# A change to a kernel

A Trainium2 kernel in raw Bass. Each change is traced through the code before it is run; then its result is given, and at the end why.

## The inputs

From the reference program:

~~~python
kernel_name = 'mk_sandwich_d1_jaxref_r2_2c6d74'
_drawn_inputs = setup_inputs
def setup_inputs(seed: int=0):
    np.random.seed(seed)
    _w = jnp.asarray
    def _L0_attn_setup():
        import jax, jax.numpy as jnp
        import numpy as np
        NUM_HEADS = 16
        key = jax.random.key(seed)
        ks = jax.random.split(key, 9)
        B, S, D = (2, 1024, 1024)
        scale = 1.0 / np.sqrt(D).astype(np.float32)
        x = jax.random.normal(ks[0], (B, S, D), jnp.float32)
        wq = jax.random.normal(ks[1], (D, D), jnp.float32) * scale
        wk = jax.random.normal(ks[2], (D, D), jnp.float32) * scale
        wv = jax.random.normal(ks[3], (D, D), jnp.float32) * scale
        wo = jax.random.normal(ks[4], (D, D), jnp.float32) * scale
        bq = jax.random.normal(ks[5], (D,), jnp.float32) * 0.02
        bk = jax.random.normal(ks[6], (D,), jnp.float32) * 0.02
        bv = jax.random.normal(ks[7], (D,), jnp.float32) * 0.02
        bo = jax.random.normal(ks[8], (D,), jnp.float32) * 0.02
        return {'x': x, 'wq': wq, 'bq': bq, 'wk': wk, 'bk': bk, 'wv': wv, 'bv': bv, 'wo': wo, 'bo': bo}
    _L0_attn_in = _L0_attn_setup()
    def _L0_ffn_setup():
        import jax, jax.numpy as jnp
        import numpy as np
        B, T, D = (4, 512, 1024)
        N, S, H = (8, 8, 8)
        ETA = 1.0
        key = jax.random.key(seed)
        ks = jax.random.split(key, 9)
        return {'x': jax.random.normal(ks[0], (B, T, D), jnp.float32), 'select_weight': jax.random.normal(ks[1], (N, D, S), jnp.float32) / D, 'select_mean_diff': jax.random.normal(ks[2], (N, D), jnp.float32) / D, 'imp_center': jax.random.normal(ks[3], (N,), jnp.float32), 'imp_slope': jax.random.normal(ks[4], (N,), jnp.float32) * 5.0, 'lora_update': jax.random.normal(ks[5], (N, D, H), jnp.float32) * 0.02, 'lora_degen': jax.random.normal(ks[6], (N, D, H), jnp.float32) * 0.02, 'bias_w': jax.random.normal(ks[7], (N, D), jnp.float32) * 0.02, 'debias_w': jax.random.normal(ks[8], (N, D), jnp.float32) * 0.02}
    _L0_ffn_in = _L0_ffn_setup()
    _d = {'L0_attn_x': _L0_attn_in['x'], 'L0_attn_wq': _L0_attn_in['wq'], 'L0_attn_bq': _L0_attn_in['bq'], 'L0_attn_wk': _L0_attn_in['wk'], 'L0_attn_bk': _L0_attn_in['bk'], 'L0_attn_wv': _L0_attn_in['wv'], 'L0_attn_bv': _L0_attn_in['bv'], 'L0_attn_wo': _L0_attn_in['wo'], 'L0_attn_bo': _L0_attn_in['bo'], 'L0_ffn_select_weight': _L0_ffn_in['select_weight'], 'L0_ffn_select_mean_diff': _L0_ffn_in['select_mean_diff'], 'L0_ffn_imp_center': _L0_ffn_in['imp_center'], 'L0_ffn_imp_slope': _L0_ffn_in['imp_slope'], 'L0_ffn_lora_update': _L0_ffn_in['lora_update'], 'L0_ffn_lora_degen': _L0_ffn_in['lora_degen'], 'L0_ffn_bias_w': _L0_ffn_in['bias_w'], 'L0_ffn_debias_w': _L0_ffn_in['debias_w']}
    _x0 = _d['L0_attn_x']
    _d['L0_attn_x'] = jax.random.normal(jax.random.fold_in(jax.random.key(seed), 1), (2, 2048, 1024), dtype=_x0.dtype)
    del _x0
    return _d
def setup_inputs(seed=0):
    import zlib
    import numpy as np
    out = dict(_drawn_inputs(seed))
    spreads = {}
    factors = {'L0_attn_bq': 4.513, 'L0_attn_bk': 8.0, 'L0_ffn_debias_w': 5.239}
    for name, (base, spread) in spreads.items():
        noise = np.random.default_rng([zlib.crc32(name.encode()), seed]).standard_normal(out[name].shape)
        drawn = base * np.exp(spread * noise) if base else spread * noise
        out[name] = jnp.asarray(drawn.astype(out[name].dtype))
    for name, factor in factors.items():
        out[name] = (out[name] * factor).astype(out[name].dtype)
    return out
~~~

## The kernel

This version passes the check below. Parts that the changes do not touch are left out, as marked.

~~~python
import math
from collections import namedtuple
from contextlib import ExitStack
import concourse.bass as bass
from concourse import mybir
ALU = mybir.AluOpType
ACT = mybir.ActivationFunctionType
F32 = mybir.dt.float32
F16 = mybir.dt.float16
AX_X = mybir.AxisListType.X
P = 128
B, S, D, H = 2, 2048, 1024, 16
HD = D // H
BH = B * H
KT = D // P
# ... lines 16 to 21 left out
X_SCALE, W_SCALE, QKV_SCALE, P_SCALE = 2.0 ** 4, 2.0 ** 8, 2.0 ** 3, 2.0 ** 8
LOG_P_SCALE = math.log(P_SCALE)
PROJ_UNSCALE = QKV_SCALE / (X_SCALE * W_SCALE)
SOFTMAX_SCALE = HD ** -0.5 / QKV_SCALE ** 2
OUT_UNSCALE = 1.0 / (QKV_SCALE * W_SCALE)
FFN_SCALE = 2.0 ** 12
# ... lines 28 to 31 left out
W_COLS = KT * P + P
# ... lines 33 to 59 left out
P_BLOCKS, HL_BLOCKS, PT_BLOCKS, T_RING = 24, 40, 40, 16
TASK_BLOCKS = [step.blocks for p in range(PAIRS) for step in steps_of(p) for h in range(2)]
def ring(capacity):
    at, before, live, pos = [], [], [], 0
    for n, nb in enumerate(TASK_BLOCKS):
        pos = 0 if pos + nb > capacity else pos
        before.append([m for m in live if at[m] < pos + nb and pos < at[m] + TASK_BLOCKS[m]])
# ... lines 67 to 73 left out
N_UNIT = 12
UNITS = {"start": [(m, c) for c in range(4) for m in "vkq"],
# ... lines 76 to 88 left out
order_of = lambda p: UNITS["start" if p == 0 else KIND.get(p - 1, "mid")]
WHICH = {"q": 0, "k": 1, "v": 2}
# ... lines 91 to 96 left out
units_of = lambda p: min(p + 1, PAIRS - 1)
SPLITS = {"mid": {2: "q", 5: "k", 14: "v"}, "pre": {2: "q", 13: "k", 16: "v"}, "turn": {2: "q", 13: "k", 16: "v"}}
SPLITS["first"] = {1: "v", 4: "q", 7: "k", 14: "v"}
SPLITS["prelast"], SPLITS["last"] = {2: "q"}, {}
last_step = lambda kind, m: max(i for i, (u, part, n) in enumerate(UNIT_AT[kind]) if UNITS[kind][u][0] == m)
assert all(last_step(kind, m) < i for kind in ("mid", "pre", "turn") for i, m in SPLITS[kind].items() if m != "q")
LN_TILES = S // P
NORM_STEPS = {tile: [divmod(7 * tile + i, NSTEP) for i in (2, 4, 6)] for tile in range(LN_TILES)}
def norm_tiles(p, i, part):
    return [tile for tile, at in NORM_STEPS.items() if at[part] == (p, i)]
TURN_CHUNKS = [0, 1, 3, 2]
# ... lines 108 to 114 stand in the diff
LAST_CHUNK = N_UNIT - 3
X_RING = 8
def units_ending(kind, i):
    return [u for u, part, n in UNIT_AT[kind][i:i + 1] if part == n - 1] if i >= 0 else []
def attend_phase(nc, x, w_pairs, mask_in, xn_scratch, o_scratch, arena, fin):
    with ExitStack() as ctx:
        sb = lambda name, shape, dt: ctx.enter_context(nc.sbuf_tensor(name, shape, dt))
        sem = lambda name: ctx.enter_context(nc.semaphore(name))
        xt = arena[:].rearrange("p (l k n) -> p l k n", l=2, k=KT)
        w_raw = sb("w_raw", [P, W_COLS], F32)
        w = fin["w_qkv"]
        bias_cols = sb("bias_cols", [P, 2], F32)
        bv_row = sb("bv_row", [P, P], F32)
        full = [sb(f"full{i}", [P, 512], F32) for i in range(2)]
        nat = [sb(f"nat{i}", [P, 4, S], F16) for i in range(2)]
        v = [sb(f"v{i}", [P, QT, 2, 2, HD + 2], F16) for i in range(2)]
        probs = sb("probs", [P, P_BLOCKS * P], F32)
        hl = sb("hl", [P, 2 * HL_BLOCKS * P], F16)
        pt = sb("pt", [P, 2 * PT_BLOCKS, P], F16)
# ... lines 134 to 142 left out
        o_hl = sb("o_hl", [P, 2, 4, 2, 2 * HD], F16)
# ... lines 144 to 151 left out
        odd_mean = sb("odd_mean", [P, 1], F32)
# ... lines 153 to 162 left out
        x_loaded = [sem(f"x_loaded{i}") for i in range(X_RING + 1)]
        stats_done = sem("stats_done_a")
        moments_done = sem("moments_done_a")
        odd_mean_done = sem("odd_mean_done")
        odd_square_done = sem("odd_square_done")
        first_ps_done = sem("first_ps_done")
        var_done = sem("var_done_a")
        rstd_done = sem("rstd_done_a")
        x_norm_done = sem("x_norm_done")
        xn_hi_done = sem("xn_hi_done")
# ... lines 173 to 178 stand in the diff
        full_done = sem("full_done")
        unit_hi_done = sem("unit_hi_done")
        unit_lo_done = sem("unit_lo_done")
        s_done = sem("s_done")
        mask_done = sem("mask_done")
        max_done = sem("max_done")
        bias_done = sem("bias_done")
        exp_done = sem("exp_done")
        p_hi_done = sem("p_hi_done")
        p_lo_done = sem("p_lo_done")
# ... lines 189 to 207 left out
        ffn_hi_done = sem("ffn_hi_done")
        wo_sum_done = sem("wo_sum_done")
        wo_mean_done = sem("wo_mean_done")
        wo_centered = sem("wo_centered")
        wo_hi_done = sem("wo_hi_done")
        wo_lo_done = sem("wo_lo_done")
        wo_lo_late = sem("wo_lo_late")
        x_view = x.rearrange("(b t p) d -> b t p d", b=B, p=P)
        v_left = v[PAIRS % 2][:].rearrange("p t l h f -> p (t l h f)")
        wo_raw = ([nat[PAIRS % 2][:, k, :].bitcast(F32) for k in range(4)]
# ... lines 218 to 223 stand in the diff
            for p in range(PAIRS):
                body(p, KIND.get(p, "mid"))
        def step_of(p, i, kind):
            if i + LAG < NSTEP:
                return p, i + LAG
            return None if kind == "last" else (p + 1, i + LAG - NSTEP)
        def weight_at(p, m):
            return 3 * p + ({"k": 1, "v": 2, "q": 3} if p else {"v": 1, "k": 2, "q": 3})[m]
        def next_split(p, i):
            p, i = divmod(p * NSTEP + i, NSTEP)
            kind = KIND.get(p, "mid")
            m = SPLITS[kind].get(i) if p >= 0 else None
# ... lines 236 to 239 left out
        def bank_of(p, u):
            return s_ps[S_RING - 1][:, 0:512] if p == 0 and u % 2 and u < LAST_CHUNK else u_ps[:]
        def dst_of(p, m, c, part):
            if m == "v":
                return v[p % 2][:, 4 * c:4 * c + 4, part, :, 0:HD]
            return nat[p % 2][:, 2 * WHICH[m] + part, c * 512:(c + 1) * 512]
# ... lines 246 to 249 left out
        def probs_of(n):
            return probs[:, P_AT[n] * P:(P_AT[n] + TASK_BLOCKS[n]) * P]
# ... lines 252 to 263 left out
            return xt[:, part, :, i * P:(i + 1) * P]
        def first_ps(i):
            return s_ps[i % 2][:].rearrange("p (k n) -> p k n", k=KT)
        def shaped(m, tile):
            return tile[:].rearrange("p (t h f) -> p t h f", t=4, h=2) if m == "v" else tile[:]
        block = ctx.enter_context(nc.Block())
        @block.sync
        def _(sp):
            def load_x(tile, sem_, b, t):
                sp.dma_start(tile, x_view[b, t]).then_inc(sem_, 16)
            def transpose_x(n, i, source):
# ... lines 275 to 280 stand in the diff
                sp.dma_start(w_raw[:], w_pairs[p % HALF_PAIRS, WHICH[m]]).then_inc(w_loaded, 16)
            def transpose_probs(p, i):
                for h in range(2):
                    n = NTASK * p + 2 * i + h
                    read = max([n - T_RING] + PT_BEFORE[n]) + 1
                    if read >= 1:
                        sp.wait_ge(pv_done, read)
                    sp.wait_ge(p_lo_done, n + 1)
                    sp.dma_start_transpose(pt_of(n), hl_of(n, 2)).then_inc(pt_done[n % T_RING], 16)
            def store_rows(p, half):
                sp.wait_ge(o_lo_done, 2 * p + half + 1)
# ... lines 292 to 295 left out
            def body(p, kind):
                for i in range(NSTEP):
                    n = TURN_STEPS.get(kind, {}).get(i)
# ... lines 299 to 303 left out
                    for tile in norm_tiles(*((p, i - 1) if i else (p - 1, NSTEP - 1)), 2):
                        sp.wait_ge(xn_lo_done, LN_TILES + tile + 1)
                        sp.dma_start(xn_scratch[tile], xn[:]).then_inc(xn_stored, 16)
                        if tile + 1 < LN_TILES:
                            load_x(x_in[:], x_loaded[X_RING], 1, tile + 1)
                    if p == 0 and i == 0:
                        load_x(x_in[:], x_loaded[X_RING], 1, 0)
# ... lines 311 to 314 left out
                    if split:
                        target, m = split
                        after = {"q": (target + 1, "k"), "k": (target, "v"), "v": (target, "q")}[m]
                        if after[0] < PAIRS:
                            load_weight(*after)
# ... lines 320 to 326 left out
                    if kind == "last":
                        for k in ([0, 1] if i == 0 else [i + 1] if i < KT - 2 else []):
# ... lines 329 to 332 left out
                            if k == 6:
                                sp.wait_ge(w_lo_done, 3 * PAIRS)
# ... lines 335 to 338 left out
                        for tile, source in fin["row_loads"]:
                            sp.dma_start(tile, source).then_inc(rows_loaded, 16)
                    if kind == "last" and i == KT:
                        sp.wait_ge(wo_lo_done, 1)
                        sp.dma_start(wo_raw[KT - 1], fin["w_view"][KT - 1]).then_inc(wo_loaded[KT - 1], 16)
                    if kind == "last" and KT <= i < KT + 3:
                        for tile, source in fin["loads"][2 * (i - KT):2 * (i - KT + 1)]:
                            sp.dma_start(tile, source).then_inc(fin_loaded, 16)
                    if kind == "last" and i == NSTEP - LAG:
                        fin["load_o"](sp, 1)
                        fin["load_x"](sp, 1)
# ... lines 350 to 369 stand in the diff
                    load_weight(1, "v")
                transpose_probs(0, i)
            pairs(body)
        @block.tensor
        def _(pe):
            def scores(p, i):
                n = NTASK * p + 2 * i
                for t, k0, nb, acc in steps_of(p)[i].parts:
                    pe.wait_ge(unit_lo_done, units_before(p, [("q", t // 4)] + [("k", c) for c in range((k0 + nb + 3) // 4)]))
                if n >= S_RING - 1:
                    pe.wait_ge(exp_done, n + 2 - S_RING)
# ... lines 381 to 406 left out
                for at, (k, acc) in enumerate(blocks):
                    hi, lo = pt_of(n)[:, at, :], pt_of(n)[:, step.blocks + at, :]
                    v_hi, v_lo = (v[p % 2][:, k, part, h, 0:HD + 1] for part in range(2))
                    dst = o_acc[:, acc, h, :]
                    first = step.opens and h == 0 and at == 0
                    last = step.closes and h == 1 and at == step.blocks - 1
                    nc.tensor.matmul(dst, lo, v_hi, start=first, stop=False)
                    nc.tensor.matmul(dst, hi, v_lo, start=False, stop=False)
                    mm = nc.tensor.matmul(dst, hi, v_hi, start=False, stop=last)
                mm.then_inc(pv_done, 1)
            def first_tile(i):
# ... lines 418 to 424 stand in the diff
                    pe.wait_ge(xn_lo_done, i - 1)
                for k in range(KT):
                    last = nc.tensor.transpose(s_ps[i % 2][:, k * P:(k + 1) * P], x_first[i][:, k * P:(k + 1) * P],
                                               fin["ident"][:])
                last.then_inc(first_ps_done, 1)
            def project(p, u, a0, a1):
                m, c = order_of(p)[u]
                bank = bank_of(p, u)
                hi, lo = (w[:, WHICH[m], part, :].rearrange("p (k n) -> p k n", k=KT) for part in range(2))
                if a0 == 0:
                    pe.wait_ge(w_lo_done, weight_at(p, m))
                    if p == HALF_PAIRS:
                        tiles = LN_TILES - PE_TILES + 4 * (TURN_CHUNKS.index(c) + 1)
                        for i in range(4):
                            pe.wait_ge(xt_done[i], 4 * tiles)
                    if p == 0 and m != "v":
                        for i in range(4 * c, 4 * c + 4):
                            first_tile(i)
                    free = N_UNIT * p + u if p >= 1 or u >= LAST_CHUNK else u - 1
                    if free >= 1:
                        pe.wait_ge(full_done, free)
                for a in range(a0, a1):
                    k, toks = (a, slice(c * 512, (c + 1) * 512)) if m != "v" else (
                        a % KT, slice((4 * c + a // KT) * P, (4 * c + a // KT + 1) * P))
                    first, last = a == 0, a == ATOMS[m] - 1
                    if p == 0 and m == "v" and a % KT == 0:
                        first_tile(4 * c + a // KT)
                    if m == "v":
                        dst = bank[:, a // KT * P:(a // KT + 1) * P]
                        nc.tensor.matmul(dst, xt[:, 1, k, toks], hi[:, k, :], start=first, stop=False)
                        nc.tensor.matmul(dst, xt[:, 0, k, toks], lo[:, k, :], start=False, stop=False)
                        mm = nc.tensor.matmul(dst, xt[:, 0, k, toks], hi[:, k, :], start=False, stop=last)
                    else:
                        nc.tensor.matmul(bank, lo[:, k, :], xt[:, 0, k, toks], start=first, stop=False)
                        nc.tensor.matmul(bank, hi[:, k, :], xt[:, 1, k, toks], start=False, stop=False)
                        mm = nc.tensor.matmul(bank, hi[:, k, :], xt[:, 0, k, toks], start=False, stop=last)
                    if last:
                        mm.then_inc(unit_done, 1)
            def body(p, kind):
                for i in range(NSTEP):
                    step = step_of(p, i, kind)
                    if step:
                        scores(*step)
                    for u, part, count in UNIT_AT[kind][i:i + 1]:
                        atoms = ATOMS[order_of(units_of(p))[u][0]] // count
                        project(units_of(p), u, part * atoms, (part + 1) * atoms)
# ... lines 471 to 482 stand in the diff
            for i in range(LAG):
                scores(0, i)
                project(0, LAST_CHUNK + i, 0, ATOMS[order_of(0)[LAST_CHUNK + i][0]])
            pairs(body)
            pe.wait_ge(exp_done, NTASK * PAIRS)
            pe.wait_ge(wo_lo_done, WO_LOW_EARLY)
            pe.wait_ge(wo_lo_late, KT - WO_LOW_EARLY)
            pe.wait_ge(fin["ot_loaded"][0], 16)
            for h in range(2):
                project_half(nc, fin, 0, h)
        @block.vector
        def _(dve):
# ... lines 495 to 510 left out
            def norm_apply(i, tile):
                dve.wait_ge(rstd_done, i + 1)
                if by_scalar(i):
                    nc.vector.tensor_scalar(tile, tile, odd_mean[:], rstd[:, i % 2:i % 2 + 1], ALU.add,
                                            ALU.mult).then_inc(x_norm_done, 1)
                else:
                    nc.vector.tensor_scalar(tile, tile, moments[:, 0:1], rstd[:, i % 2:i % 2 + 1], ALU.subtract,
                                            ALU.mult).then_inc(x_norm_done, 1)
            def xn_low(i, tile, out):
                dve.wait_ge(xn_hi_done, i + 1)
                nc.vector.scalar_tensor_tensor(out[:, D:2 * D], tile, X_SCALE, out[:, 0:D], ALU.mult,
                                               ALU.subtract).then_inc(xn_lo_done, 1)
            def first_low(i):
                if i < PE_TILES:
                    dve.wait_ge(xn_hi_done, i + 1)
                    nc.vector.scalar_tensor_tensor(first_xt(i, 1), first_ps(i), X_SCALE, first_xt(i, 0), ALU.mult,
                                                   ALU.subtract).then_inc(xn_lo_done, 1)
# ... lines 528 to 540 stand in the diff
                bank = bank_of(p, u)
                dve.wait_ge(unit_done, N_UNIT * p + u + 1)
                dve.wait_ge(w_lo_done, weight_at(p, m))
                if N_UNIT * p + u >= 2:
                    dve.wait_ge(unit_lo_done, N_UNIT * p + u - 1)
                if m == "v":
                    nc.vector.scalar_tensor_tensor(full[u % 2][:].rearrange("p (t f) -> p t f", t=4),
                                                   bank.rearrange("p (t f) -> p t f", t=4), PROJ_UNSCALE,
                                                   bv_row[:].unsqueeze(1).broadcast_to([P, 4, P]), ALU.mult,
                                                   ALU.add).then_inc(full_done, 1)
                else:
                    nc.vector.tensor_scalar(full[u % 2][:], bank, PROJ_UNSCALE,
                                            bias_cols[:, WHICH[m]:WHICH[m] + 1], ALU.mult, ALU.add).then_inc(full_done, 1)
            def row_max(p, i):
# ... lines 555 to 567 left out
                for h in range(2):
# ... lines 569 to 574 left out
                    for (t, k0, nb, acc), first, end in places:
                        found += 1
                        dve.wait_ge(max_done, found)
                        nc.vector.tensor_scalar(exp_bias[:, step.round, acc, h:h + 1], neg_max[:, step.round, acc, h:h + 1],
                                                SOFTMAX_SCALE, LOG_P_SCALE, ALU.mult, ALU.add).then_inc(bias_done, 1)
# ... lines 580 to 586 left out
            def output_read(p, r):
# ... lines 588 to 592 left out
                nc.vector.tensor_tensor(o_part[:], o_acc[:, 0:2], factor[:].unsqueeze(3).broadcast_to([P, 2, 2, HD + 1]),
                                        ALU.mult).then_inc(part_done, 1)
# ... lines 595 to 598 left out
                nc.vector.tensor_tensor(o_rows[:, 1, slot_of(rounds_of(p)[r][1]) % 4], o_acc[:, 2, :, 0:HD],
                                        inv_short[:].unsqueeze(2).broadcast_to([P, 2, HD]), ALU.mult).then_inc(
# ... lines 601 to 610 left out
            def center_wo(k):
                raw, mean = wo_raw[k], wo_mean[:, k:k + 1]
                if k >= WO_BY_ACT:
                    dve.wait_ge(wo_loaded[k], 16)
                    nc.vector.tensor_reduce(mean, raw, AX_X, ALU.add).then_inc(wo_sum_done, 1)
                dve.wait_ge(wo_sum_done, k + 1)
                nc.vector.tensor_scalar(mean, mean, 1.0 / D, None, ALU.mult).then_inc(wo_mean_done, 1)
                dve.wait_ge(wo_mean_done, k + 1)
                nc.vector.tensor_scalar(raw, raw, mean, W_SCALE, ALU.subtract, ALU.mult).then_inc(wo_centered, 1)
# ... lines 620 to 626 left out
            def split_ffn_weights():
                low, bias_hi, bias_lo = slice(0, LOWS), slice(BIAS_HI, BIAS_HI + N_EXP), slice(BIAS_LO, BIAS_LO + N_EXP)
                dve.wait_ge(ffn_hi_done, 4)
                for to, raw, hi, rows, scale in (("ffn_lo", "ffn_w", "ffn_hi", slice(0, P), FFN_SCALE),
                                                 ("mix_w2", "degen", "mix_w1", low, W_SCALE),
                                                 ("mix_w2", "bias", "bias_hi", bias_lo, W_SCALE)):
                    nc.vector.scalar_tensor_tensor(fin[to][rows], fin[raw][rows], scale, fin[hi][rows], ALU.mult,
                                                   ALU.subtract)
            def body(p, kind):
                for i in range(NSTEP):
# ... lines 637 to 652 left out
                    for tile in norm_tiles(p, i, 0):
                        norm_stats(LN_TILES + tile, x_in[:], x_loaded[X_RING], tile)
# ... lines 655 to 658 left out
                    if kind == "last":
                        if i == 6:
                            dve.wait_ge(unit_done, N_UNIT * PAIRS)
                            nc.vector.memset(fin["mix_w2"][:], 0.0).then_inc(mix_set, 1)
                            nc.vector.memset(fin["bias"][:], 0.0).then_inc(mix_set, 1)
# ... lines 664 to 667 left out
                        for n, row in enumerate(("bo_row", "degen", "bias")):
# ... lines 669 to 677 left out
            norm_stats(0, x_first[0], x_loaded[0], 0)
            for j in range(LN_TILES // 2):
                even, odd = 2 * j, 2 * j + 1
                norm_apply(even, x_first[even % X_RING])
                if even + 2 < LN_TILES:
                    norm_stats(even + 2, x_first[(even + 2) % X_RING], x_loaded[(even + 2) % X_RING], (even + 2) // X_RING)
                norm_apply(odd, x_first[odd % X_RING])
# ... lines 685 to 688 left out
                for u in START_AT.get(j, []):
                    unit_full(0, u)
            for u in range(FIRST_LATE, LAST_CHUNK):
                unit_full(0, u)
            dve.wait_ge(consts_loaded, 32)
            for i in range(LAG):
                row_max(0, i)
                unit_full(0, LAST_CHUNK + i)
                if i == 1:
                    split_weight(1, "k")
            pairs(body)
        @block.scalar
        def _(act):
            def xn_high(i, tile, out):
# ... lines 703 to 712 stand in the diff
                act.wait_ge(full_done, N_UNIT * p + u + 1)
                if m == "v" and p >= 2:
                    act.wait_ge(pv_done, NTASK * (p - 1))
                if m != "v" and p >= 2:
                    act.wait_ge(s_done, NTASK * (p - 1))
                nc.scalar.activation(dst_of(p, m, c, 0), shaped(m, full[u % 2]), ACT.Copy).then_inc(unit_hi_done, 1)
            def exponentials(p, i, h):
                step, n = steps_of(p)[i], NTASK * p + 2 * i + h
                act.wait_ge(bias_done, 2 * parts_before(p, i) + (h + 1) * len(step.parts))
                if P_BEFORE[n]:
                    act.wait_ge(p_lo_done, max(P_BEFORE[n]) + 1)
                at = 0
                for t, k0, nb, acc in step.parts:
                    cols = slice(at, at + nb * P)
                    last = nc.scalar.activation(probs_of(n)[:, cols], s_ps[n % S_RING][:, cols], ACT.Exp,
                                                bias=exp_bias[:, step.round, acc, h:h + 1], scale=SOFTMAX_SCALE)
# ... lines 729 to 733 left out
                nc.scalar.activation(hl_of(n, 0), probs_of(n), ACT.Copy).then_inc(p_hi_done, 1)
            def chunk_factors(p, r):
# ... lines 736 to 739 left out
                for h in range(2):
                    last = nc.scalar.activation(factor[:, :, h], exp_bias[:, r, 0:2, h], ACT.Exp,
                                                bias=bias_min[:, h:h + 1], scale=-1.0)
                last.then_inc(factor_done, 1)
            def rows_high(n):
# ... lines 745 to 748 left out
                nc.scalar.activation(o_hl[:, :, :, 0].rearrange("p w t c -> p (w t) c"),
                                     o_rows[:].rearrange("p w t h f -> p (w t) (h f)"), ACT.Copy).then_inc(o_hi_done, 1)
            def wo_sum(k):
                act.wait_ge(wo_loaded[k], 16)
                nc.scalar.activation(xn[:, 0:D], wo_raw[k], ACT.Copy, accum_out=wo_mean[:, k:k + 1]).then_inc(wo_sum_done, 1)
            def wo_high(k):
                act.wait_ge(wo_centered, k + 1)
                act.wait_ge(unit_done, N_UNIT * PAIRS)
                nc.scalar.activation(fin["w_hi"][:, k, :], wo_raw[k], ACT.Copy).then_inc(wo_hi_done, 1)
            def row_sum(n, row):
                act.wait_ge(rows_loaded, 16 * len(fin["row_loads"]))
                nc.scalar.activation(fin["mix_w1"][:], row, ACT.Copy, scale=1.0 / D,
                                     accum_out=row_mean[:, n:n + 1]).then_inc(fin_mean_done, 1)
            def ffn_high(n):
                bias_hi, bias_lo = slice(BIAS_HI, BIAS_HI + N_EXP), slice(BIAS_LO, BIAS_LO + N_EXP)
                to, raw, rows, scale = (("ffn_hi", "ffn_w", slice(0, P), FFN_SCALE),
                                        ("mix_w1", "degen", slice(0, P), W_SCALE),
                                        ("mix_w2", "bias", bias_hi, W_SCALE), ("bias_hi", "bias", bias_lo, W_SCALE))[n]
                act.wait_ge(fin_centered, 3)
                act.wait_ge(fin_loaded, 16 * len(fin["loads"]))
                nc.scalar.activation(fin[to][rows], fin[raw][rows], ACT.Copy, scale=scale).then_inc(ffn_hi_done, 1)
            def body(p, kind):
                for i in range(NSTEP):
# ... lines 772 to 792 left out
                    for n, row in enumerate(("bo_row", "degen", "bias")):
                        if kind == "last" and i == 11 + n:
                            row_sum(n, fin[row][:])
                    if kind == "last" and i == 15:
                        for n in range(4):
                            ffn_high(n)
                    for tile in norm_tiles(p, i, 1):
                        if tile > 0:
                            act.wait_ge(xn_stored, 16 * tile)
                        xn_high(LN_TILES + tile, x_in[:], xn)
                if kind == "last":
                    rows_high(2 * p + 1)
            def odd_stats(i):
                act.wait_ge(x_loaded[i % X_RING], 16 * (i // X_RING + 1))
# ... lines 807 to 816 stand in the diff
                    act.wait_ge(first_ps_done, i + 1)
# ... lines 818 to 824 stand in the diff
                first_high(2 * j)
                if j in FIRST_SPLITS:
                    split_weight(0, FIRST_SPLITS[j])
                first_high(2 * j + 1)
                if 2 * j + 3 < LN_TILES:
                    odd_stats(2 * j + 3)
                for u in START_AT.get(j, []):
                    unit_high(0, u)
            for u in range(FIRST_LATE, LAST_CHUNK):
                unit_high(0, u)
# ... lines 835 to 840 stand in the diff
                unit_high(0, LAST_CHUNK + i)
                if i == 1:
                    split_weight(1, "k")
            pairs(body)
        @block.gpsimd
        def _(pool):
            nc.gpsimd.memset(eps[:], EPS).then_inc(pool_set, 1)
            nc.gpsimd.memset(minus_half[:], -0.5).then_inc(pool_set, 1)
            pool.wait_ge(pool_set, 2)
            def norm_scale(i):
                if i >= 1:
                    pool.wait_ge(rstd_done, i)
                if by_scalar(i):
                    pool.wait_ge(odd_square_done, i // 2 + 1)
                    nc.gpsimd.tensor_scalar(var_eps[:], odd_square[:], 1.0 / D, EPS, ALU.mult, ALU.add).then_inc(var_done, 1)
# ... lines 856 to 871 left out
            def long_rows(p, r):
# ... lines 873 to 876 left out
                nc.gpsimd.tensor_tensor(o_rows[:, 0, slot_of(rounds_of(p)[r][0]) % 4], o_long[:, :, 0:HD],
                                        inv_long[:].unsqueeze(2).broadcast_to([P, 2, HD]), ALU.mult).then_inc(
# ... lines 879 to 913 left out
            for j in range(LN_TILES // 2):
# ... lines 915 to 917 left out
                for u in START_AT.get(j - 1, []):
# ... lines 919 to 921 left out
            for u in range(FIRST_LATE, LAST_CHUNK):
                unit_low(0, u)
            for i in range(LAG):
                for h in range(2):
                    probs_low(0, i, h)
                unit_low(0, LAST_CHUNK + i)
            pairs(body)
def finish_inputs(nc, ctx, x, o_scratch, wo, b_o, ident_in, ffn_in, ffn_probe, ffn_mix, own_in, rank_in, center, slope):
    arena = ctx.enter_context(nc.sbuf_tensor("arena", [P, 2 * KT * S], F16))
# ... lines 931 to 940 left out
    sem = lambda name: ctx.enter_context(nc.semaphore(name))
# ... lines 942 to 944 left out
    w_qkv = outer("w", [P, 3, 2, KT * P], F16)
    x_raw = outer("x_in", [P, D], F32)
    x_pair = outer("xn", [P, 2 * D], F16)
    fin = dict(
# ... lines 949 to 951 left out
        x_first=[x_raw[:], x_pair[:].bitcast(F32)],
# ... lines 953 to 959 left out
        w_hi=by_block(place(KT * D, F16)),
        w_lo=by_block(place(KT * D, F16)),
        bo_row=place(D, F32),
        ffn_w=by_block(place(KT * FF, F32)),
        ffn_hi=by_block(place(KT * FF, F16)),
        ffn_lo=by_block(place(KT * FF, F16)),
        probe=by_block(place(KT * 2 * N_EXP, F32)),
        degen=place(D, F32),
        bias=place(D, F32),
        bias_hi=place(D, F16),
        mix_w1=place(D, F16),
        mix_w2=place(D, F16),
# ... lines 972 to 983 left out
    def load_x(sp, m):
        sp.dma_start(fin["x_first"][m % 3], fin["x_view"][m // QT, m % QT]).then_inc(fin["x_loaded"][m % 3], 16)
    fin["load_o"], fin["load_x"] = load_o, load_x
    fin["row_loads"] = [(fin["bo_row"][:], b_o.partition_broadcast(P)),
                        (fin["degen"][0:LOWS], ffn_mix[0:LOWS]), (fin["degen"][LOWS:P], ffn_mix[0:LOWS]),
                        (fin["bias"][BIAS_HI:BIAS_HI + N_EXP], ffn_mix[LOWS:]),
                        (fin["bias"][BIAS_LO:BIAS_LO + N_EXP], ffn_mix[LOWS:])]
# ... lines 991 to 1004 left out
def finish_phase(nc, fin, out):
    with ExitStack() as ctx:
        sb = lambda name, shape, dt: ctx.enter_context(nc.sbuf_tensor(name, shape, dt))
        sem = lambda name: ctx.enter_context(nc.semaphore(name))
# ... lines 1009 to 1023 left out
        fin["x_first"].append(sb("x_in_c", [P, D], F32)[:])
        x_in = fin["x_first"]
# ... lines 1026 to 1028 left out
        x2_hl = ring(2, "x2_hl", [P, 2 * D], F16)
        x2t = ring(2, "x2t", [P, 2 * KT, P], F16)
# ... lines 1031 to 1046 left out
        ident16 = sb("ident16_c", [P, P], F16)
        low_rank = sb("low_rank", [P, LOWS], F32)
        mix = sb("mix", [P, 2 * P], F16)
        mix_t = sb("mix_t", [P, 2 * P], F16)
# ... lines 1051 to 1139 left out
        def _(pe):
            def project(m, h):
                if h == 0:
                    pe.wait_ge(ot_loaded[m % OT], 16 * (m // OT + 1))
                if m >= 2:
                    pe.wait_ge(attn_done, 2 * (m - 2) + 1 + h)
                project_half(nc, fin, m, h)
# ... lines 1147 to 1185 left out
            def step(m, has):
                if has(0) and m >= 1:
                    project(m, 0)
# ... lines 1189 to 1202 left out
                if has(0) and m >= 1:
                    project(m, 1)
# ... lines 1205 to 1210 left out
        def _(dve):
# ... lines 1212 to 1215 left out
            def attention_out(m, h):
# ... lines 1217 to 1220 left out
                nc.vector.scalar_tensor_tensor(attn[m % 2][:, halves[h]], proj_ps[m % 2][h][:], OUT_UNSCALE,
                                               bo_row[:, halves[h]], ALU.mult, ALU.add).then_inc(attn_done, 1)
            def residual(m):
# ... lines 1224 to 1228 left out
                nc.vector.scalar_tensor_tensor(x1[m % X1][:], attn[m % 2][:], attn_rstd[m % SC][:], x_in[m % XIN],
                                               ALU.mult, ALU.add).then_inc(x1_done, 1)
# ... lines 1231 to 1249 left out
            def gate_logits(m):
                dve.wait_ge(dots_ps_done, m + 1)
                dve.wait_ge(norm2_done, m + 1)
                counted(nc.vector.scalar_tensor_tensor(dots[:], dots_ps[:, 0:128], DOTS_UNSCALE, offsets[:, 0:128],
                                                       ALU.mult, ALU.subtract))
                nc.vector.scalar_tensor_tensor(dist, dots_ps[:, DIF], -2.0 * DOTS_UNSCALE * DIST_SCALE, offsets[:, DIF],
                                               ALU.mult, ALU.add).then_inc(dots_read, 1)
                settled()
                dve.wait_ge(dots_read, m + 1)
                counted(nc.vector.scalar_tensor_tensor(dots2[:], dots[:, SEL], DIST_SCALE, dots[:, SEL], ALU.mult, ALU.mult))
# ... lines 1260 to 1264 left out
                counted(nc.vector.tensor_tensor(score, num, inv, ALU.mult))
# ... lines 1266 to 1268 left out
                nc.vector.tensor_tensor(logit, off, slope_row[:], ALU.mult).then_inc(logit_done, 1)
            def gates(m):
# ... lines 1271 to 1280 left out
                counted(nc.vector.tensor_scalar(sel_out[m % 2][:], sel_scale[m % 2][:], 1.0 / W_SCALE, None, ALU.mult))
                counted(nc.vector.tensor_scalar(sel_rest[m % 2][:], sel_scale[m % 2][:], -1.0 / X_SCALE, 1.0 / X_SCALE,
                                                ALU.mult, ALU.add))
                counted(nc.vector.scalar_tensor_tensor(first, gate, sel_scale[m % 2][:], rank[:], ALU.is_equal, ALU.mult))
# ... lines 1285 to 1294 left out
                counted(nc.vector.tensor_tensor(low_rank[:].rearrange("p (n h) -> p n h", n=N_EXP),
                                                dots[:, LOW].rearrange("p (n h) -> p n h", n=N_EXP),
                                                chosen.unsqueeze(2).broadcast_to([P, N_EXP, N_LOW]), ALU.mult))
# ... lines 1298 to 1303 left out
            def ffn_out(m):
# ... lines 1305 to 1308 left out
                nc.vector.scalar_tensor_tensor(y[m % 2][:], x2[m % X2][:], sel_rest[m % 2][:], mixed[m % 2][:], ALU.mult,
                                               ALU.add).then_inc(y_done, 1)
            def last_residual(m):
# ... lines 1312 to 1314 left out
                if m < LAST:
                    nc.vector.scalar_tensor_tensor(result[m % 2][:], y[m % 2][:], y_rstd[m % SC][:], x1[m % X1][:],
                                                   ALU.mult, ALU.add).then_inc(result_done, 1)
                else:
                    for h in range(2):
                        nc.vector.scalar_tensor_tensor(result[m % 2][:, halves[h]], y[m % 2][:, halves[h]],
                                                       y_rstd[m % SC][:], x1[m % X1][:, halves[h]], ALU.mult,
                                                       ALU.add).then_inc(result_done, 1)
            def step(m, has):
                if m == 0:
                    dve.wait_ge(own_ps_done, 1)
                    nc.vector.tensor_tensor(own_dots[:], dots_ps[0:2 * N_EXP, :], own[:], ALU.mult).then_inc(own_done, 1)
                if m == 1:
                    dve.wait_ge(offsets_ps_done, 1)
                    nc.vector.tensor_copy(offsets[:, 0:128], dots_ps[:, 0:128]).then_inc(offsets_done, 1)
                    nc.vector.tensor_scalar(offsets[:, DIF], dots_ps[:, DIF], DIST_SCALE, None, ALU.mult).then_inc(
# ... lines 1331 to 1357 left out
        def _(act):
            def sum_squares(n, tile, to, done):
                nc.scalar.activation(square[n][:], tile, ACT.Square, accum_out=to).then_inc(done, 1)
# ... lines 1361 to 1365 left out
            def x1_moments(m):
# ... lines 1367 to 1370 left out
                nc.scalar.activation(square[0][:], x1[m % X1][:], ACT.Copy, scale=-1.0 / D,
                                     accum_out=neg_mean[m % SC][:]).then_inc(x1_mean_done, 1)
                act.wait_ge(x1_mean_done, m + 1)
                nc.scalar.activation(square[0][:], x1[m % X1][:], ACT.Square, bias=neg_mean[m % SC][:],
                                     accum_out=x1_sum[m % SC][:]).then_inc(x1_sum_done, 1)
            def x2_norm(m):
# ... lines 1377 to 1380 left out
                nc.scalar.activation(x2[m % X2][:], x1[m % X1][:], ACT.Identity, bias=shift[m % SC][:],
                                     scale=x1_rstd[m % SC][:]).then_inc(x2_done, 1)
            def x2_high(m):
# ... lines 1384 to 1386 left out
                nc.scalar.activation(x2_hl[m % 2][:, 0:D], x2[m % X2][:], ACT.Copy).then_inc(x2_hi_done, 1)
            def last_high():
                act.wait_ge(dots_ps_done, LAST - 1)
                for h in range(2):
                    act.wait_ge(last_ps_done, h + 1)
                    nc.scalar.activation(last_half(h, 0), proj_ps[(LAST - 1) % 2][h][:], ACT.Copy).then_inc(x2_hi_done, 1)
            def gate_exp(m):
                act.wait_ge(logit_done, m + 1)
                nc.scalar.activation(select[:, 6, :], select[:, 5, :], ACT.Exp, scale=-1.0).then_inc(gate_exp_done, 1)
            def mix_transposed(m):
# ... lines 1397 to 1399 left out
                nc.scalar.activation(mix_t[:], mix_ps[:], ACT.Copy).then_inc(mix_t_done, 1)
            def ffn_gated(m):
                for h in range(2):
# ... lines 1403 to 1405 left out
                    nc.scalar.activation(mixed[m % 2][:, halves[h]], ffn_ps[h][:], ACT.Copy,
                                         scale=sel_out[m % 2][:]).then_inc(mixed_done, 1)
# ... lines 1408 to 1433 left out
        def _(pool):
            nc.gpsimd.memset(minus_half[:], -0.5).then_inc(set_done, 1)
            pool.wait_ge(set_done, 1)
            def zero_mean_rstd(m, total, var, rstd, total_done, var_done, rstd_done, read):
# ... lines 1438 to 1440 left out
                nc.gpsimd.tensor_scalar(var[m % SC][:], total[m % SC][:], 1.0 / D, EPS, ALU.mult, ALU.add).then_inc(
# ... lines 1442 to 1444 left out
            def x2_scale(m):
# ... lines 1446 to 1450 left out
                nc.gpsimd.tensor_scalar(x1_mean_sq[at][:], x1_sum[at][:], 1.0 / D, None, ALU.mult).then_inc(part2_done, 1)
                nc.gpsimd.tensor_scalar(x1_var[at][:], x1_sum[at][:], X_SCALE ** -2 / D, X_SCALE ** -2 * EPS, ALU.mult,
# ... lines 1453 to 1456 left out
                nc.gpsimd.tensor_tensor(shift[at][:], neg_mean[at][:], x1_rstd[at][:], ALU.mult).then_inc(shift_done, 1)
                pool.wait_ge(part2_done, 2 * m + 1)
                nc.gpsimd.tensor_tensor(part2[at][:], x1_mean_sq[at][:], x1_rstd[at][:], ALU.mult).then_inc(part2_done, 1)
                pool.wait_ge(part2_done, 2 * m + 2)
                nc.gpsimd.tensor_tensor(norm2[at][:], part2[at][:], x1_rstd[at][:], ALU.mult).then_inc(norm2_done, 1)
# ... lines 1462 to 1469 left out
def attention_ffn(nc, x, w_pairs, w_o, b_o, ffn_in, ffn_probe, ffn_mix, center, slope, ident, mask, own,
                  rank, out):
    xn_scratch = nc.dram_tensor("xn_scratch", (S // P, P, 2 * D), F16, kind="Internal").ap()
    o_scratch = nc.dram_tensor("o_scratch", (B, QT, P, KT, 2 * P), F16, kind="Internal").ap()
    with ExitStack() as ctx:
        fin = finish_inputs(nc, ctx, x, o_scratch, w_o, b_o, ident, ffn_in, ffn_probe, ffn_mix, own, rank, center, slope)
        attend_phase(nc, x, w_pairs, mask, xn_scratch, o_scratch, fin["arena"], fin)
        finish_phase(nc, fin, out)
def kernel(L0_attn_x, L0_attn_wq, L0_attn_bq, L0_attn_wk, L0_attn_bk, L0_attn_wv, L0_attn_bv, L0_attn_wo, L0_attn_bo,
# ... lines 1479 to 1489 left out
    bias = np.zeros((hp, 3, P, P), np.float32)
    bias[:, 0, :, 0], bias[:, 1, :, 0] = a(L0_attn_bq).reshape(hp, P), a(L0_attn_bk).reshape(hp, P)
    bias[:, 2] = np.broadcast_to(a(L0_attn_bv).reshape(hp, 1, P), (hp, P, P))
    w_pairs = np.concatenate([w_in, bias], axis=3)
    expert = np.concatenate([np.repeat(np.arange(N_EXP), N_SEL), N_EXP + np.repeat(np.arange(N_EXP), N_LOW),
                             np.arange(N_EXP)])
    arrays = {
        "x": a(L0_attn_x).reshape(B * S, D),
        "w_pairs": w_pairs,
# ... lines 1499 to 1521 left out
~~~

## The check

Each version is built for the chip and then run in the instruction-level simulator with its race detector on. The run must end, and the outputs must be finite and agree with the reference within bounds. A version can fail by a data race, a semaphore race, a deadlock, NaN or inf, wrong values, a read of memory that it has not written, or a refusal by the build. The simulator fills memory that was never written with NaN and refuses most reads of bytes that still belong to an earlier tile.

## Change 1, to the kernel above

~~~diff
--- before.py
+++ after.py
@@ -108,7 +108,7 @@
 TURN_TILES = [4 * c + i for c in TURN_CHUNKS for i in range(4)]
 TURN_STEPS = {"pre": {i: n for n, i in enumerate((6, 7, 9, 10, 11, 13, 14, 16))},
               "turn": {i: 8 + n for n, i in enumerate((0, 1, 3, 4, 5, 7, 8, 9))}}
-PE_TILES = 4
+PE_TILES = 8
 START_AT = {2: [0], 3: [1], 4: [2], 5: [3], 6: [4, 5], 7: [6]}
 FIRST_LATE = 7
 FIRST_SPLITS = {0: "v", 1: "k", 2: "q"}
@@ -173,6 +173,7 @@
         xn_lo_done = sem("xn_lo_done")
         xt_done = [sem(f"xt_done{i}") for i in range(4)]
         w_loaded = sem("w_loaded")
+        first_loaded = {m: sem(f"first_loaded_{m}") for m in "vkq"}
         w_hi_done = sem("w_hi_done")
         w_lo_done = sem("w_lo_done")
         unit_done = sem("unit_done")
@@ -218,6 +219,8 @@
                   + [v_left[:, k * 2 * D:(k + 1) * 2 * D].bitcast(F32) for k in range(2)] + [w_raw[:, 0:D]])
         wo_raw.append(wo_raw[0])
         pt_left = pt[:].rearrange("p b n -> p (b n)")
+        first_raw = {"v": w_raw[:], "k": probs[:, 512:512 + W_COLS], "q": probs[:, 512 + W_COLS:512 + 2 * W_COLS]}
+        first_square = probs[:, 0:512].bitcast(F16)
         x_first = ([nat[1][:, k, :].bitcast(F32) for k in range(4)]
                    + [pt_left[:, k * 2 * D:(k + 1) * 2 * D].bitcast(F32) for k in range(X_RING - 4)])
         def pairs(body):
@@ -275,6 +278,8 @@
                 tok = i * P
                 sp.dma_start_transpose(xt.rearrange("p l k n -> p (l k) n")[:, :, tok:tok + P], source).then_inc(
                     xt_done[n % 4], 16)
+            def load_first_weight(m):
+                sp.dma_start(first_raw[m], w_pairs[0, WHICH[m]]).then_inc(first_loaded[m], 16)
             def load_weight(p, m):
                 if weight_at(p, m) > 1:
                     sp.wait_ge(w_lo_done, weight_at(p, m) - 1)
@@ -350,20 +355,19 @@
                 if kind == "last":
                     store_rows(p, 1)
             load_x(x_first[0], x_loaded[0], 0, 0)
-            load_weight(0, "v")
+            load_first_weight("v")
             sp.dma_start(fin["ident"][:], fin["ident_in"]).then_inc(consts_loaded, 16)
             sp.dma_start(mask[:], mask_in).then_inc(consts_loaded, 16)
             for i in range(1, X_RING):
                 load_x(x_first[i], x_loaded[i], 0, i)
+                if i in (3, 5):
+                    load_first_weight({3: "k", 5: "q"}[i])
             for i in range(LN_TILES):
                 sp.wait_ge(xn_lo_done, i + 1)
                 if i + X_RING < LN_TILES:
                     load_x(x_first[i % X_RING], x_loaded[i % X_RING], 0, i + X_RING)
                 if i >= PE_TILES:
                     transpose_x(i, i, first_hl(i))
-                after = {1: "k", 3: "q"}.get(i)
-                if after:
-                    load_weight(0, after)
             load_weight(1, "k")
             for i in range(LAG):
                 if i == 2:
@@ -418,7 +422,7 @@
                 if i < PE_TILES:
                     pe.wait_ge(xn_lo_done, i + 1)
                 else:
-                    pe.wait_ge(xt_done[i % 4], 16 * (i // 4))
+                    pe.wait_ge(xt_done[i % 4], 16 * ((i - PE_TILES) // 4 + 1))
             def transpose_first(i):
                 pe.wait_ge(x_norm_done, i + 1)
                 if i >= 2:
@@ -471,12 +475,18 @@
                     for h in range(2):
                         times_v(p, i, h)
             pe.wait_ge(consts_loaded, 32)
-            for i in range(PE_TILES):
+            for i in range(4):
                 transpose_first(i)
                 if i >= 1:
                     project(0, 0, (i - 1) * KT, i * KT)
             project(0, 0, 3 * KT, 4 * KT)
-            for u in range(1, LAST_CHUNK):
+            transpose_first(4)
+            project(0, 1, 0, KT)
+            transpose_first(5)
+            transpose_first(6)
+            project(0, 2, 0, KT)
+            transpose_first(7)
+            for u in range(3, LAST_CHUNK):
                 project(0, u, 0, ATOMS[order_of(0)[u][0]])
             pe.wait_ge(set_done, 2)
             pe.wait_ge(full_done, LAST_CHUNK)
@@ -528,13 +538,14 @@
                 else:
                     xn_low(i, x_first[i % X_RING], first_hl(i))
             def split_weight(p, m):
+                raw = w_raw[:] if p else first_raw[m]
                 dve.wait_ge(w_hi_done, weight_at(p, m))
                 if m == "v":
-                    nc.vector.tensor_scalar(bv_row[:], w_raw[:, KT * P:W_COLS], QKV_SCALE, None, ALU.mult)
+                    nc.vector.tensor_scalar(bv_row[:], raw[:, KT * P:W_COLS], QKV_SCALE, None, ALU.mult)
                 else:
-                    nc.vector.tensor_scalar(bias_cols[:, WHICH[m]:WHICH[m] + 1], w_raw[:, KT * P:KT * P + 1], QKV_SCALE,
+                    nc.vector.tensor_scalar(bias_cols[:, WHICH[m]:WHICH[m] + 1], raw[:, KT * P:KT * P + 1], QKV_SCALE,
                                             None, ALU.mult)
-                nc.vector.scalar_tensor_tensor(w[:, WHICH[m], 1, :], w_raw[:, 0:KT * P], W_SCALE, w[:, WHICH[m], 0, :],
+                nc.vector.scalar_tensor_tensor(w[:, WHICH[m], 1, :], raw[:, 0:KT * P], W_SCALE, w[:, WHICH[m], 0, :],
                                                ALU.mult, ALU.subtract).then_inc(w_lo_done, 1)
             def unit_full(p, u):
                 m, c = order_of(p)[u]
@@ -703,10 +714,13 @@
                 act.wait_ge(x_norm_done, i + 1)
                 nc.scalar.activation(out[:, 0:D], tile, ACT.Copy, scale=X_SCALE).then_inc(xn_hi_done, 1)
             def split_weight(p, m):
-                act.wait_ge(w_loaded, 16 * weight_at(p, m))
-                if p >= 1:
+                if p == 0:
+                    act.wait_ge(first_loaded[m], 16)
+                else:
+                    act.wait_ge(w_loaded, 16 * (weight_at(p, m) - 3))
                     act.wait_ge(unit_done, units_before(p - 1, [(m, c) for c in range(4)]))
-                nc.scalar.activation(w[:, WHICH[m], 0, :], w_raw[:, 0:KT * P], ACT.Copy, scale=W_SCALE).then_inc(
+                raw = w_raw[:] if p else first_raw[m]
+                nc.scalar.activation(w[:, WHICH[m], 0, :], raw[:, 0:KT * P], ACT.Copy, scale=W_SCALE).then_inc(
                     w_hi_done, 1)
             def unit_high(p, u):
                 m, c = order_of(p)[u]
@@ -807,10 +821,10 @@
                 if i >= 2:
                     act.wait_ge(x_norm_done, i - 1)
                     act.wait_ge(var_done, i - 1)
-                nc.scalar.activation(probs[:, 0:D], x_first[i % X_RING], ACT.Copy, scale=-1.0 / D,
+                nc.scalar.activation(first_square, x_first[i % X_RING], ACT.Copy, scale=-1.0 / D,
                                      accum_out=odd_mean[:]).then_inc(odd_mean_done, 1)
                 act.wait_ge(odd_mean_done, i // 2 + 1)
-                nc.scalar.activation(probs[:, D:2 * D], x_first[i % X_RING], ACT.Square, bias=odd_mean[:],
+                nc.scalar.activation(first_square, x_first[i % X_RING], ACT.Square, bias=odd_mean[:],
                                      accum_out=odd_square[:]).then_inc(odd_square_done, 1)
             def first_high(i):
                 if i < PE_TILES:
@@ -818,7 +832,7 @@
                     nc.scalar.activation(first_xt(i, 0), first_ps(i), ACT.Copy, scale=X_SCALE).then_inc(xn_hi_done, 1)
                 else:
                     if i >= PE_TILES + 4:
-                        act.wait_ge(xt_done[i % 4], 16 * (i // 4 - 1))
+                        act.wait_ge(xt_done[i % 4], 16 * ((i - PE_TILES) // 4))
                     xn_high(i, x_first[i % X_RING], first_hl(i))
             odd_stats(1)
             for j in range(LN_TILES // 2):
@@ -835,6 +849,7 @@
             for i in range(4):
                 act.wait_ge(xt_done[i], 16 * (LN_TILES - PE_TILES) // 4)
             act.wait_ge(xn_lo_done, LN_TILES)
+            act.wait_ge(w_lo_done, 3)
             for i in range(LAG):
                 for h in range(2):
                     exponentials(0, i, h)
~~~

### Trace

1. The diff, in order:
   - `PE_TILES` goes from 4 to 8.
   - Three semaphores `first_loaded_v/k/q` appear.
   - `first_raw` names `w_raw` and two ranges of `probs`. `first_square` is `probs[:, 0:512]` as F16.
   - sync gets `load_first_weight`, issued early. The loads inside the tile loop go.
   - The tensor engine's `first_tile` wait changes, and `transpose_first(4..7)` is interleaved with units 1 and 2.
   - DVE and ACT `split_weight` read `raw`, and the `w_loaded` count shifts by 3.
   - `odd_stats` writes its throwaway output to `first_square`.
   - The `first_high` wait changes, and ACT gains `w_lo_done >= 3` before `exponentials`.

2. Space and shape. `W_COLS = 8*128+128 = 1152`. `probs` has 24*128 = 3072 F32 columns. k takes 512..1664 and q takes 1664..2816, inside 3072. `first_square` is 1024 F16 elements = D, over columns 0..512. The three ranges are disjoint. Nothing in SBUF grows.

3. Is the F16 output with `accum_out` legal and accurate? The accumulator adds fp32 results along the free dimension, as the Trainium skill's page on ScalarE activation tables states, so the F16 cast touches only the discarded output. `row_sum` already pairs an F16 output (`mix_w1`) with `accum_out`. The squares are tens at most and stay finite in F16.

4. Copy and Square now write the same bytes; are they ordered? For i=1, Square waits for `odd_mean_done >= 1`, the Copy's completion. For i=3, Copy waits for `var_done >= 2`. Pool's scale for tile 1 waits for `odd_square_done >= 1` before its var increment, so Square of tile 1 is complete. For i=15, `var_done >= 14` covers tile 13 alike. Both overlaps are ordered by waits.

5. First weights. Each load has its own semaphore; ACT waits for 16 on it, so transfers in flight cannot fill one another's count. `weight_at(0)` gives v=1, k=2, q=3, matching `FIRST_SPLITS` {0: v, 1: k, 2: q}. DVE waits for `w_hi_done` 1, 2, 3 and reads the same `raw`, so the DMA landed before either reader.

6. Could a later writer hit the raw weights?
   - `w_raw`: `load_weight(1, "k")` has `weight_at` 4 and waits for `w_lo_done >= 3`.
   - `probs`: `exponentials(0, 0, h)` follows the new `act.wait_ge(w_lo_done, 3)`, which also covers the DVE reads of the bias columns issued ahead of the low splits on that strict FIFO.
   - ACT's raw reads are behind `w_hi_done`, hence behind `w_lo_done`.

7. The `w_loaded` count. The first increment now comes from (1, k): ACT waits for 16*(4-3) = 16. (1, v) gives 5, so 32; (1, q) gives 48. For p=2, k is 7, so 64. Each load waits for the previous low split, so only one is in flight. The counts agree.

8. The `xt_done` counts. Transposed tiles are now 8..15, with semaphore i%4.
   - `first_tile(8)` waits for 16, tile 11 for 16, tile 12 for 32, tile 15 for 32.
   - ACT reuses the high/low slot at i=12 once `xt_done[0] >= 16`, tile 8's transpose; i=15 needs tile 11's.
   - ACT's closing wait is 16*8//4 = 32.
   - At `HALF_PAIRS`, the first chunk gives tiles = 8+4 = 12, wait 48 = 32 plus one new transpose per semaphore. The last gives 24, wait 96 = 32+64.

   The body of `first_hl` is left out; the distance of four tiles between slot reuses is unchanged.

9. Do the extra PE tiles race on sources or PSUM? `transpose_first(4)` waits for `x_norm_done >= 5` and reads `x_first[4]`. Tile 12's load into that slot waits for `xn_lo_done >= 5`, which follows ACT's high part and therefore `first_ps_done >= 5`. For PSUM, tile i takes `s_ps[i % 2]` and waits for `xn_lo_done >= i-1`, the low pass of tile i-2. Tile 6 waits for 5, so tile 4's readers are done. Tile 7 waits for 6.

10. Can units 1 and 2 collide with those transposes? Unit 1 uses `s_ps[S_RING - 1][:, 0:512]`, unit 2 uses `u_ps`. The value of `S_RING` is left out. With 2 it would be `s_ps[1]`, where tile 5 is transposed without waiting for `full_done`. Each score buffer is 1024 F32 = two banks; three of them with one bank each for `u_ps` and `o_acc` (390 F32) fill exactly eight banks. This fits a ring of three, though the printed lines do not fix it. With three, unit 1 is in `s_ps[2]`.

11. Does the new PE order deadlock? Units are v0, k0, q0, v1, and so on.
    - `transpose_first(4)` needs `x_norm_done` 5 from DVE j=2, which depends on tiles through 3.
    - `project(0, 1)` needs `w_lo_done` 2 from j=1 and tiles 0..3; free is 0, so there is no `full_done` wait.
    - `transpose_first(5)` needs x_norm 6 and low 4. ACT j=2 can do high 4, q's split, high 5; DVE then finishes lows 4 and 5 and reaches `unit_full(0, 0)` with `unit_done` 1 already met.
    - `transpose_first(6)` needs x_norm 7 from the start of DVE j=3 and low 5.
    - `project(0, 2)` needs `w_lo_done` 3 and `full_done` 1, both from j=2.
    - `transpose_first(7)` needs x_norm 8. ACT issued `odd_stats(7)` at the end of j=2, so it does not depend on high 6. Low 6 is reachable since tile 6 precedes unit 2.
    - DVE then does `unit_full(0, 1)` at j=3, met by unit 1.

12. Later trips. Unit 3 waits for `full_done` 2 and lows 5..8, all by j=3; DVE wants it at j=5. Unit 5 needs `full_done` 4 from j=5 and is consumed at j=6. Unit 6 needs `full_done` 5 and transposes of tiles 8..11, issued on sync after their lows; it is consumed at j=7. No wait loops back.

13. Coverage of units 1 and 2. Their `ATOMS` must be `KT` for `last` to fire; for k and q, `k = a` indexes the eight contraction blocks, so 0..`KT` is the whole unit. `unit_done` counts remain 1, 2, 3. Tiles 4..7 write `first_xt` in both parts, and units 3, 4 and 5 read them after `first_tile`'s low waits.

14. Forecast: the version should pass. The riskiest new access is the k and q weights parked in `probs`; it is closed by `act.wait_ge(w_lo_done, 3)` before the first exponentials. The remaining doubt is the undisplayed `S_RING` and `first_hl`.

Verdict before the run: it passes the check (chance of passing: 87 in 100).

### Result

The version passed the check. It also gave the right result on a Trainium2 chip.

## Why change 1 passed

A near version failed with a semaphore race:

~~~text
SemaphoreRace: Activation (I-37533) waits for semaphore $136 w_loaded >= 32, which can be met by SP (I-59) (incremented it to 32) and also by SP (I-62) (incremented it to 48): on hardware the wait may pass after either.
~~~

From that version to this one:

~~~diff
--- before.py
+++ after.py
@@ -174,4 +174,5 @@
         xt_done = [sem(f"xt_done{i}") for i in range(4)]
         w_loaded = sem("w_loaded")
+        first_loaded = {m: sem(f"first_loaded_{m}") for m in "vkq"}
         w_hi_done = sem("w_hi_done")
         w_lo_done = sem("w_lo_done")
@@ -279,5 +280,5 @@
                     xt_done[n % 4], 16)
             def load_first_weight(m):
-                sp.dma_start(first_raw[m], w_pairs[0, WHICH[m]]).then_inc(w_loaded, 16)
+                sp.dma_start(first_raw[m], w_pairs[0, WHICH[m]]).then_inc(first_loaded[m], 16)
             def load_weight(p, m):
                 if weight_at(p, m) > 1:
@@ -483,10 +484,8 @@
             project(0, 1, 0, KT)
             transpose_first(5)
+            transpose_first(6)
             project(0, 2, 0, KT)
-            for i in (6, 7):
-                transpose_first(i)
-                project(0, 3, (i - 6) * KT, (i - 5) * KT)
-            project(0, 3, 2 * KT, 4 * KT)
-            for u in range(4, LAST_CHUNK):
+            transpose_first(7)
+            for u in range(3, LAST_CHUNK):
                 project(0, u, 0, ATOMS[order_of(0)[u][0]])
             pe.wait_ge(set_done, 2)
@@ -716,6 +715,8 @@
                 nc.scalar.activation(out[:, 0:D], tile, ACT.Copy, scale=X_SCALE).then_inc(xn_hi_done, 1)
             def split_weight(p, m):
-                act.wait_ge(w_loaded, 16 * weight_at(p, m))
-                if p >= 1:
+                if p == 0:
+                    act.wait_ge(first_loaded[m], 16)
+                else:
+                    act.wait_ge(w_loaded, 16 * (weight_at(p, m) - 3))
                     act.wait_ge(unit_done, units_before(p - 1, [(m, c) for c in range(4)]))
                 raw = w_raw[:] if p else first_raw[m]
~~~

The place most easily broken is the startup weight loads. They are now issued without waiting for each other: v goes to `w_raw`, k and q to ranges of `probs`. In the near version all three did `.then_inc(w_loaded, 16)`, and ACT waited for `w_loaded >= 16 * weight_at(p, m)`, which is 32 for k. The message says SP (I-59) reaching 32 and SP (I-62) reaching 48 can both meet that wait; likely these are the k and q loads.

The rule comes from the message, and the Trainium skill's DMA page supports it: a DMA's engines finish independently, so two in flight on one semaphore can fill each other's count.

This version keeps `first_loaded[m]`, one per load, and waits for 16 on it. Later loads stay on `w_loaded`, with `16 * (weight_at(p, m) - 3)`, so (1, k) waits for 16. `load_weight` holds each one behind the previous low split by `w_lo_done`. That serialising wait also covered the three first loads in the kernel before the change.

Before the first exponentials reuse `probs`, `act.wait_ge(xn_lo_done, LN_TILES)` already covers the DVE reads of the k and q weights, and `act.wait_ge(w_lo_done, 3)` covers them again. A run without that line: not run.

The trace in hindsight. The forecast was right. Step 5 decided it: each first load has its own semaphore, so transfers in flight "cannot fill one another's count", which is the fault the near version's message reports. Step 7 recounted the shifted `w_loaded` values correctly, and step 6 closed the reuse of `w_raw` and `probs`. Step 10 guessed a score ring of three because `S_RING` is not printed; step 8 left the body of `first_hl` open; step 11 placed the DVE lows and weight splits on left-out lines. The pass shows none of these broke this version, without showing the value of `S_RING`. The chip result is reported separately as right.

To carry over. When a change lets several DMA loads that used to be serialised by a wait fly together, check that each has its own completion semaphore, or that every increment a wait does not count is ordered after that wait or after the increments it counts, and recount every later wait on the old one. When the loads land in borrowed scratch, also find the wait that holds that buffer's next writer behind the last reader.
